# A change to a kernel

A Trainium2 kernel in raw Bass for eight cores. Each change is traced through the code before it is run; then its result is given, and at the end why.

## The inputs

From the reference program:

~~~python
kernel_name = 'mk_vit_tower_cls_d1_tok_img768_r4_4e0fca'
~~~

The reference program's inputs, by name, type and shape, before any split over the cores:

~~~text
x: float32 [64, 224, 224, 3]
cls_tok: float32 [1, 1, 192]
L0_tok_W: float32 [192, 768]
L0_tok_b: float32 [192]
L0_tok_cls_token: float32 [1, 1, 192]
L0_tok_pos_embed: float32 [1, 197, 192]
L0_attn_W_attn: float32 [192, 576]
L0_attn_b_attn: float32 [576]
L0_attn_W_proj: float32 [192, 192]
L0_attn_b_proj: float32 [192]
L0_ffn_phi: float32 [64, 16, 192]
L0_ffn_ln_g: float32 [64, 192]
L0_ffn_ln_b: float32 [64, 192]
L0_ffn_w1: float32 [64, 192, 384]
L0_ffn_b1: float32 [64, 384]
L0_ffn_w2: float32 [64, 384, 192]
L0_ffn_b2: float32 [64, 192]
~~~

## The kernel

This version passes the check below. Parts that the changes do not touch are left out, as marked.

~~~python
from contextlib import ExitStack
import concourse.bass as bass
from concourse import mybir
F32 = mybir.dt.float32
F32R = mybir.dt.float32r
ALU = mybir.AluOpType
ACT = mybir.ActivationFunctionType
AX = mybir.AxisListType
def vit_tower(
    nc: bass.Bass,
    xT_in: bass.AP,
    WT_in: bass.AP,
# ... lines 13 to 25 left out
):
    B, _, KC, TOK = xT_in.shape
    EMB = WT_in.shape[2]
    TT = TOK // 2
# ... lines 30 to 32 left out
    HG = 4
    GROUPS = HEADS // HG
    FC = 96
    NX = 2 * w12_in.shape[0]
    SJ = phiT_in.shape[2]
    SLOTS = 128 * SJ
    NPX = SLOTS // NX
# ... lines 40 to 52 left out
    REST = EMB - 128
    YW = EMB + 1
    GE = NX // SJ
    GX = 2 * GE
    WIDE = 3 * HID
    DEN_BLOCKS = (-(-2 * TOK // 32), -(-TOK // 32))
# ... lines 59 to 61 left out
    with ctx:
        def sb(name, shape, dtype=F32):
            return ctx.enter_context(nc.sbuf_tensor(name, shape, dtype))
        def sbp(phase, name, shape, dtype=F32):
            return phase.enter_context(nc.sbuf_tensor(name, shape, dtype))
        def sem(name):
            return ctx.enter_context(nc.semaphore(name))
        def wait_past(eng, signal, value):
            if value > 0:
                eng.wait_ge(signal, value)
        ctx.enter_context(nc.allow_non_contiguous_dma(reason="rows of a token's features or of a patch"))
        ct_d = nc.dram_tensor("combine_scratch", (B, 128, SJ * TOK), F32, kind="Internal").ap()
        ps = ctx.enter_context(nc.psum_tensor("ps", [128, 8, 512], F32))
        ident = sb("ident", [128, 128])
        minus_half = sb("minus_half", [128, 32])
# ... lines 77 to 83 left out
        h2_all = sb("h2_all", [TT, B, 2, EMB])
# ... lines 85 to 88 left out
        Td_all = [sb(f"Td{u}", [128, SJ, TOK]) for u in range(2)]
# ... lines 90 to 93 left out
        phase_a = ExitStack()
# ... lines 95 to 100 left out
        qk_twice = sbp(phase_a, "qk_twice", [128, 2, GROUPS, TOK])
        q_high = sbp(phase_a, "q_high", [128, GROUPS, TOK], F32R)
        xn1T = sbp(phase_a, "xn1T", [FC + 1, 2, TOK])
        bproj = sbp(phase_a, "bproj", [LOADED, EMB])
        mask = sbp(phase_a, "mask", [TT, CAUS])
        qT = sbp(phase_a, "qT", [128, GROUPS, TOK], F32R)
        k_high = sbp(phase_a, "k_high", [128, GROUPS, TOK], F32R)
        k_rest = sbp(phase_a, "k_rest", [128, GROUPS, TOK], F32R)
        S = sbp(phase_a, "S", [TT, HEADS, CAUS])
        vaug = sbp(phase_a, "vaug", [TT, 2, HEADS, 2 * HS])
# ... lines 111 to 120 stand in the diff
        mv1 = sbp(phase_a, "mv1", [TT, 2, 2])
        ve1 = sbp(phase_a, "ve1", [TT, 2])
        rs1 = sbp(phase_a, "rs1", [TT, 2])
        onT = sbp(phase_a, "onT", [128, GROUPS, TOK])
        st2 = sbp(phase_a, "st2", [TT, 2, 6])
        mv2 = sbp(phase_a, "mv2", [TT, 2, 2])
# ... lines 127 to 135 stand in the diff
        turned = [sbp(phase_a, f"turned{part}", [128, 2, blocks, 32]) for part, blocks in enumerate(DEN_BLOCKS)]
        den, rden = [t_[:, 0, :, :] for t_ in turned], [t_[:, 1, :, :] for t_ in turned]
        tok_four = turned[0][:, :, :, :].rearrange("p u b c -> p (u b c)")[:, 0:SJ // 2 * TOK].rearrange(
            "p (j t) -> p j t", j=SJ // 2)
# ... lines 140 to 142 left out
        def Td(i):
            return Td_all[i % 2]
        def xn2(i):
            return xn2_all[:, 2 * (i % 2):2 * (i % 2) + 2, :]
# ... lines 147 to 152 left out
        phi_loaded = sem("phi_loaded")
# ... lines 154 to 164 left out
        phisq_ready = sem("phisq_ready")
        phisum_ready = sem("phisum_ready")
# ... lines 167 to 173 stand in the diff
            eng.dma_start(xT, xT_in[i]).then_inc(x_loaded, 16)
        def load_w(eng, p):
# ... lines 176 to 178 left out
        def setup_sp(sp):
            for c in range(CHUNKS):
# ... lines 181 to 187 stand in the diff
            for c in range(CHUNKS):
                act.dma_start(WT[:, chunk(c), :], WT_in[:, chunk(c), :]).then_inc(first_loaded[c], 16)
# ... lines 190 to 192 left out
            for dst, src in ((gT, gT_in), (bT, bT_in), (b1T, b1T_in)):
                act.dma_start(dst[:, :, :], src).then_inc(cols_loaded, 16)
        def setup_pool(pool):
            pool.memset(ident[:, :], 0.0).then_inc(pool_set, 1)
            pool.memset(minus_half[:, :], -0.5).then_inc(pool_set, 1)
# ... lines 198 to 201 left out
            pool.affine_select(out=ident[:, :], in_=ident[:, :], compare_op=ALU.not_equal, fill=1.0,
# ... lines 203 to 206 left out
                                   pattern=[[-1, TT]], channel_multiplier=1).then_inc(mask_set, 1)
        def setup_phi_pool(pool):
# ... lines 209 to 215 stand in the diff
            dve.memset(vaug[:, :, :, :], 1.0)
            dve.memset(xn1T[FC:FC + 1, 0, :], 1.0)
            dve.memset(xn2_all[:, :, EMB:], 1.0).then_inc(dve_set, 1)
            dve.wait_ge(ident_set, 1)
            dve.tensor_reduce(parity[:, :], ident[:, :].rearrange("p (s u r) -> p s u r", s=4, u=2)[:, :, 1, :],
# ... lines 221 to 232 stand in the diff
                dve.tensor_reduce(phisum[:, c, :], phisq[:, c, :, :].rearrange("f j (p n) -> f p j n", p=NPX),
                                  AX.XY, ALU.add).then_inc(phisum_ready, 1)
            dve.wait_ge(phisum_ready, 2)
            dve.tensor_scalar(phisum[:, :, :], phisum[:, :, :], EPS_NORM, None, ALU.add).then_inc(phieps_ready, 1)
# ... lines 237 to 244 stand in the diff
        hb_ready = sem("hb_ready")
        st1_ready = sem("st1_ready")
# ... lines 247 to 276 left out
        ve2_ready = sem("ve2_ready")
        rs2_ready = sem("rs2_ready")
# ... lines 279 to 284 stand in the diff
        tfour_ready = sem("tfour_ready")
        ttwo_ready = sem("ttwo_ready")
# ... lines 287 to 308 left out
        LAST_TURN_BANK = (5, 0, 1, 2)
        def seg(bank, width=TOK):
# ... lines 311 to 322 left out
        class pe_att:
            @staticmethod
            def first_embed(pe):
                pe.wait_ge(ps_set, 1)
                for c in range(CHUNKS):
                    pe.wait_ge(first_loaded[c], 32)
                    ks = chunk(c)
                    for t in range(2):
                        for k in range(ks.start, ks.stop):
                            mm = pe.matmul(ps[0:TT, 4 + t, 0:EMB], xT[:, k, t * TT:(t + 1) * TT], WT[:, k, :],
                                           start=(k == 0), stop=(k == KC - 1))
                mm.then_inc(Z_ready, 1)
            @staticmethod
            def embed(pe, i, t):
# ... lines 337 to 342 left out
                for k in range(KC):
                    mm = pe.matmul(ps[0:TT, embed_bank(i), t * EMB:(t + 1) * EMB], xT[:, k, t * TT:(t + 1) * TT],
                                   WT[:, k, :], start=(k == 0), stop=(k == KC - 1))
                if t == 1:
                    mm.then_inc(Z_ready, 1)
            @staticmethod
            def turn(pe, i, src, bank, ready, done):
                if i == 0:
                    pe.wait_ge(ident_set, 1)
                pe.wait_ge(ready, i + 1)
                for t in range(2):
                    for c in range(2):
                        mm = pe.transpose(ps[0:FC, bank, c * TOK + t * TT:c * TOK + (t + 1) * TT],
# ... lines 356 to 361 stand in the diff
                        pe.wait_ge(wqk_loaded, 16)
                    pe.wait_ge(xn1T_copied, i + 1)
                    wait_past(pe, v_copied, i)
                o = ps[:, 4 + j // 2, (j % 2) * TOK:(j % 2 + 1) * TOK]
                for c in range(2):
                    n = FC + 1 - c
                    mm = pe.matmul(o, wqk[0:n, c, j, :], xn1T[0:n, c, :], start=(c == 0), stop=(c == 1))
                mm.then_inc(qk_ready, 1)
            @staticmethod
            def v(pe, i):
                if i == 0:
                    pe.wait_ge(wv_loaded, 16)
                for t in range(2):
                    for c in range(2):
                        n = FC + 1 - c
                        mm = pe.matmul(ps[0:TT, 4, t * EMB:(t + 1) * EMB], xn1T[0:n, c, t * TT:(t + 1) * TT],
                                       wv[0:n, c, :], start=(c == 0), stop=(c == 1))
                mm.then_inc(v_ready, 1)
            @staticmethod
            def scores(pe, i, j):
# ... lines 382 to 389 left out
                for lo, n, qs in ((0, TE, slice(0, TT)), (TE, TOK, slice(TT, TOK))):
                    for k, keys in enumerate((k_high, k_rest)):
                        for g in range(HG):
                            head = slice(32 * g, 32 * (g + 1))
                            mm = pe.matmul(ps[0:TT, g, lo:lo + n], qT[head, j, qs], keys[head, j, 0:n],
                                           start=(k == 0), stop=(k == 1))
                mm.then_inc(S_ready, 1)
            @staticmethod
            def probs_turn(pe, i, j):
# ... lines 399 to 403 left out
                for c in range(3):
                    for g in range(HG):
                        mm = pe.transpose(ps[0:TT, c, g * TT:(g + 1) * TT],
                                          S[:, HG * j + g, c * TT:(c + 1) * TT], ident[0:TT, 0:TT])
                mm.then_inc(PT_ready, 1)
            @staticmethod
            def weigh(pe, i, part, embedded):
# ... lines 411 to 417 left out
                for j in ((0, 1), (2,))[part]:
# ... lines 419 to 422 left out
                    for g in range(HG):
                        mm = pe.matmul(o[32 * g:32 * (g + 1), 1, :], vaug[:, 1, HG * j + g, :], PT[:, 2, HG * j + g, :],
                                       start=False, stop=True)
                mm.then_inc(O_ready, 1)
            @staticmethod
            def proj(pe, i):
# ... lines 429 to 431 left out
                for t in range(2):
                    for j in range(GROUPS):
                        mm = pe.matmul(ps[0:TT, proj_bank(i), t * EMB:(t + 1) * EMB], onT[:, j, t * TT:(t + 1) * TT],
                                       wproj[:, j, :], start=(j == 0), stop=(j == GROUPS - 1))
                mm.then_inc(proj_ready, 1)
        class act_att:
            @staticmethod
            def turn(act, i, dst, bank, ready, done):
# ... lines 440 to 445 stand in the diff
                    act.wait_ge(rest_sign_ready, 1)
                act.wait_ge(qk_spread, i + 1)
                wait_past(act, S_ready, i * GROUPS)
                act.activation(q_high[:, :, :], qk_twice[:, 0, :, :], ACT.Copy, scale=rest_sign[:, 0:1]
                               ).then_inc(q_high_ready, 1)
                act.activation(k_high[:, :, :], qk_twice[:, 1, :, :], ACT.Copy).then_inc(k_high_ready, 1)
            @staticmethod
            def v(act, i):
# ... lines 454 to 457 left out
                act.activation(vaug[:, :, :, 0:HS],
                               ps[0:TT, 4, 0:2 * EMB].rearrange("p (t n r) -> p t n r", t=2, r=HS),
                               ACT.Copy).then_inc(v_copied, 1)
# ... lines 461 to 469 left out
            def probs_turn(act, i, j):
# ... lines 471 to 473 left out
                act.activation(PT[:, :, HG * j:HG * (j + 1), :].rearrange("p c g t -> p c (g t)"),
                               ps[0:TT, 0:3, 0:HG * TT],
                               ACT.Copy).then_inc(PT_copied, 1)
# ... lines 477 to 486 left out
        class dve_att:
            @staticmethod
            def embed(dve, i):
# ... lines 490 to 496 left out
                dve.tensor_tensor(h[:, :, :], z, posb[0:TT, :, :], ALU.add).then_inc(h_ready, 1)
                layernorm_stats(dve, i, h, st1, mv1, h_ready, st1_ready, mv1_ready)
            @staticmethod
            def norm1(dve, i):
# ... lines 501 to 519 left out
            def k(dve, i):
                wait_past(dve, S_ready, i * GROUPS)
                dve.wait_ge(q_high_ready, i + 1)
                dve.scalar_tensor_tensor(out=qT[:, :, :], in0=qk_twice[:, 0, :, :], scalar=parity[:, 0:1],
                                         in1=q_high[:, :, :], op0=ALU.mult, op1=ALU.add).then_inc(q_split, 1)
# ... lines 525 to 528 left out
            def softmax(dve, i, j):
# ... lines 530 to 535 left out
                dve.scalar_tensor_tensor(out=s[:, :, 0:TT],
                                         in0=ps[0:TT, 0:HG, 0:TT],
                                         scalar=-SCALE, in1=mask[:, 0:TT].unsqueeze(1).broadcast_to([TT, HG, TT]),
                                         op0=ALU.mult, op1=ALU.add).then_inc(S_masked, 1)
                dve.scalar_tensor_tensor(out=s[:, :, TT:],
                                         in0=ps[0:TT, 0:HG, TE:TE + TOK],
                                         scalar=-SCALE, in1=mask[:, TT:].unsqueeze(1).broadcast_to([TT, HG, TOK]),
                                         op0=ALU.mult, op1=ALU.add).then_inc(S_masked, 1)
# ... lines 544 to 549 left out
            def weigh(dve, i, part):
                js = (slice(0, 2), slice(2, 3))[part]
                n = 2 * i + part + 1
                bank, blocks, width = weigh_bank(i, 2 * part), DEN_BLOCKS[part], (js.stop - js.start) * TOK
# ... lines 554 to 567 left out
                dve.tensor_tensor(onT[:, js, :].rearrange("p j t -> p (j t)"), ps[:, bank, 0:width],
                                  rden[part][:, :, :].rearrange("p b c -> p (b c)")[:, 0:width],
                                  ALU.mult).then_inc(onT_ready, 1)
            @staticmethod
            def resid(dve, i):
                dve.wait_ge(proj_ready, i + 1)
                dve.wait_ge(hb_ready, i + 1)
                dve.tensor_tensor(h2_all[:, i, :, :],
                                  ps[0:TT, proj_bank(i), 0:2 * EMB].rearrange("p (t e) -> p t e", t=2),
                                  hb[:, :, :], ALU.add).then_inc(h2_ready, 1)
                layernorm_stats(dve, i, h2_all[:, i, :, :], st2, mv2, h2_ready, st2_ready, mv2_ready)
            @staticmethod
            def norm2(dve, i):
                dve.wait_ge(rs2_ready, i + 1)
                wait_past(dve, Xs_ready, (i - 1) * 4)
                for t in range(2):
# ... lines 584 to 589 stand in the diff
            pool.wait_ge(ve_ready, i + 1)
            wait_past(pool, reader, i)
            pool.tensor_tensor(rs[:, :], ve[:, :], minus_half[0:TT, 0:2], ALU.pow).then_inc(rs_ready, 1)
        def logits_bank(i, k):
            return k if i == B - 1 else (6, 7, 5, 3)[k]
        def tokmax_bank(i):
            return 7 if i == B - 1 else 4 if i == B - 2 else 5
        class pe_moe:
            @staticmethod
            def logits(pe, i, k):
# ... lines 600 to 614 stand in the diff
                pe.wait_ge(tpart_ready, i + 1)
                if i < LAST:
                    pe.wait_ge(E_ready, 2 * i + 1)
                for t in range(2):
                    mm = pe.transpose(ps[0:TT, tokmax_bank(i), t * 128:(t + 1) * 128], tok_part[:, t * TT:(t + 1) * TT],
                                      ident[:, :])
                mm.then_inc(tpartT_ready, 1)
            @staticmethod
            def tokmax_spread(pe, i):
                pe.wait_ge(tdiag_ready, i + 1)
                for t in range(2):
                    mm = pe.matmul(ps[:, tokmax_bank(i), 256 + t * TT:256 + (t + 1) * TT], ones[:, :], tok_diag[:, t, :],
                                   start=True, stop=True)
                mm.then_inc(tbc_ready, 1)
            @staticmethod
            def shifted_turn(pe, i, embedded):
# ... lines 631 to 634 left out
                for t in range(2):
                    for j in range(SJ):
                        mm = pe.transpose(ps[0:TT, 4 + 2 * t + j // 4, (j % 4) * 128:(j % 4 + 1) * 128],
                                          Td(i)[:, j, t * TT:(t + 1) * TT], ident[:, :])
                    mm.then_inc(TdT_ready, 1)
            @staticmethod
            def last_turn(pe, k):
                pe.wait_ge(Td_last_ready, k + 1)
                for t in range(2):
                    for u in range(2):
                        mm = pe.transpose(ps[0:TT, LAST_TURN_BANK[k], (2 * t + u) * 128:(2 * t + u + 1) * 128],
                                          Td(LAST)[:, 2 * k + u, t * TT:(t + 1) * TT], ident[:, :])
                mm.then_inc(TdT_last_ready, 1)
            @staticmethod
            def dispatch(pe, i, k):
# ... lines 650 to 653 left out
                if k >= 2 or i == LAST:
                    pe.wait_ge(xs_ready, i * 4 + k - 1)
# ... lines 656 to 662 stand in the diff
            @staticmethod
            def logits(act, i, k):
                act.wait_ge(LT_ready, i * 4 + k + 1)
# ... lines 666 to 668 left out
                act.activation(LT(i)[:, 2 * k:2 * k + 2, :], seg(logits_bank(i, k)), ACT.Copy).then_inc(LT_copied, 1)
            @staticmethod
            def spread(act, i):
                act.wait_ge(tbc_ready, i + 1)
                wait_past(act, U_ready, i)
                act.activation(tok_bc[:, :], ps[:, tokmax_bank(i), 256:256 + TOK], ACT.Copy).then_inc(tbc_copied, 1)
# ... lines 675 to 678 left out
            @staticmethod
            def dispatch(act, i):
# ... lines 681 to 693 stand in the diff
            def rows(act, i, k):
                act.wait_ge(rz_ready, i * 4 + k + 1)
                o = seg(6 + k % 2, EMB + 1)
                for u in range(2):
# ... lines 698 to 700 left out
                    x_ = act.activation(xs[:, j, :], o[:, u, 0:EMB], ACT.Copy, scale=rz[:, j:j + 1])
                x_.then_inc(xs_ready, 1)
        SLOT_PARTS = (slice(0, SJ // 2), slice(SJ // 2, 3 * SJ // 4), slice(3 * SJ // 4, SJ))
        class dve_moe:
            @staticmethod
            def slotmax(dve, i, part):
                js = SLOT_PARTS[part]
                dve.wait_ge(LT_copied, i * 4 + 2 + part)
                dve.tensor_reduce(slot_max[:, js], LT(i)[:, js, :], AX.X, ALU.max).then_inc(smax_ready, 1)
            @staticmethod
            def shift(dve, i, part):
# ... lines 712 to 715 left out
                dve.tensor_tensor(Td(i)[:, js, :], LT(i)[:, js, :],
                                  slot_max[:, js].unsqueeze(2).broadcast_to([128, js.stop - js.start, TOK]),
                                  ALU.subtract).then_inc(Td_ready, 1)
            @staticmethod
            def last_shift(dve, k):
                js = slice(2 * k, 2 * k + 2)
                dve.wait_ge(LT_copied, LAST * 4 + k + 1)
                dve.tensor_reduce(slot_max[:, js], LT(LAST)[:, js, :], AX.X, ALU.max).then_inc(smax_last_ready, 1)
# ... lines 724 to 726 left out
                dve.tensor_tensor(Td(LAST)[:, js, :], LT(LAST)[:, js, :],
                                  slot_max[:, js].unsqueeze(2).broadcast_to([128, 2, TOK]),
                                  ALU.subtract).then_inc(Td_last_ready, 1)
            @staticmethod
            def tokpart(dve, i):
# ... lines 732 to 746 left out
            def tokmax(dve, i):
                dve.wait_ge(tpartT_ready, i + 1)
                dve.tensor_reduce(tok_max[:, :], ps[0:TT, tokmax_bank(i), 0:256].rearrange("p (t n) -> p t n", t=2), AX.X,
                                  ALU.max).then_inc(tmax_ready, 1)
                dve.wait_ge(tmax_ready, i + 1)
                for t in range(2):
                    d = dve.tensor_scalar(tok_diag[:, t, :], ident[0:TT, 0:TT], tok_max[:, t:t + 1], None,
                                          ALU.mult)
                d.then_inc(tdiag_ready, 1)
            @staticmethod
            def dispatch(dve, i, k):
# ... lines 758 to 769 stand in the diff
        ACT_EARLY = ["e.turn1", "e.squares", "e.qk"]
# ... lines 771 to 777 stand in the diff
                   "m.l3", "a.p2", "a.w0", "a.w1", "m.dturn", "m.x0", "m.x1", "a.proj", "m.x2", "m.x3", "z.turn2",
                   "z.l0", "z.l1", "m.tokmax", "z.d0", "z.l2", "z.x0", "z.d1", "m.spread", "z.l3", "z.x1", "z.d2",
                   "z.d3", "z.x2"]
# ... lines 781 to 789 stand in the diff
                        (0, "a.w1"): (7, 4), (0, "a.proj"): (0, 7)}
        def run_pe(pe, i, parts, order=PE_ORDER):
            for s in order:
# ... lines 793 to 798 left out
                if i == -1 and s == "e.turn1":
                    pe_att.first_embed(pe)
                    pe.wait_ge(ps_set, 2)
                if (i, s) in FILLED_EARLY:
                    bank, times = FILLED_EARLY[i, s]
# ... lines 804 to 815 left out
                elif s == "a.v":
                    pe_att.v(pe, i)
                elif s in ("a.s0", "a.s1", "a.s2"):
                    pe_att.scores(pe, i, int(s[3]))
                elif s in ("a.p0", "a.p1", "a.p2"):
                    pe_att.probs_turn(pe, i, int(s[3]))
                elif s in ("a.w0", "a.w1"):
                    pe_att.weigh(pe, i, int(s[3]), min(i + 2, B))
                elif s == "a.proj":
                    pe_att.proj(pe, i)
# ... lines 826 to 832 stand in the diff
                    pe_moe.tokmax_turn(pe, i - 1)
                elif s == "m.spread":
# ... lines 835 to 841 left out
        def run_act(act, i, parts, order=ACT_ORDER):
            for s in order:
# ... lines 844 to 846 left out
                    run_act(act, i - 1, "m", ["m" + s[1:]])
                if s[0] not in parts:
# ... lines 849 to 854 stand in the diff
                    wait_past(act, v_ready, i + 1)
                    act_att.turn(act, i + 1, xn1T, 5, xn1T_ready, xn1T_copied)
                elif s == "e.qk":
                    act_att.qk(act, i + 1)
                elif s == "e.v":
                    act_att.v(act, i + 1)
                elif s in ("a.s0", "a.s1", "a.s2"):
                    act_att.probs(act, i, int(s[3]))
                elif s in ("a.p0", "a.p1", "a.p2"):
# ... lines 864 to 870 stand in the diff
                    act_moe.spread(act, i - 1)
# ... lines 872 to 879 left out
        def run_dve(dve, i, parts, order=DVE_ORDER):
            for s in order:
# ... lines 882 to 893 left out
                elif s == "e.norm1":
                    dve_att.norm1(dve, i + 1)
                elif s in ("e.spread0", "e.spread1"):
                    dve_att.spread(dve, i + 1, int(s[8]))
                elif s == "e.k":
                    dve_att.k(dve, i + 1)
                elif s in ("a.s0", "a.s1", "a.s2"):
                    dve_att.softmax(dve, i, int(s[3]))
                elif s in ("a.weigh0", "a.weigh1"):
                    dve_att.weigh(dve, i, int(s[7]))
                elif s == "a.proj":
# ... lines 905 to 910 stand in the diff
                    dve_moe.tokpart(dve, i - 1)
                elif s == "m.tokmax":
                    dve_moe.tokmax(dve, i - 1)
                elif s in ("m.c0", "m.c1", "m.c2", "m.c3"):
                    dve_moe.last_shift(dve, int(s[3]))
                elif s in ("m.shift1", "m.shift2"):
# ... lines 917 to 919 left out
        def pool_combine(pool, i):
# ... lines 921 to 926 left out
            for j in range(0, SJ, 2):
                u_ = pool.tensor_tensor(Td(i)[:, j:j + 2, :], LT(i)[:, j:j + 2, :],
                                        tok_bc[:, :].unsqueeze(1).broadcast_to([128, 2, TOK]),
                                        ALU.subtract)
            u_.then_inc(U_ready, 1)
        def pool_shift(pool, i):
# ... lines 933 to 936 left out
            pool.tensor_tensor(Td(i)[:, js, :], LT(i)[:, js, :],
                               slot_max[:, js].unsqueeze(2).broadcast_to([128, js.stop - js.start, TOK]),
                               ALU.subtract).then_inc(Td_first_ready, 1)
# ... lines 940 to 945 stand in the diff
                    pool_combine(pool, i - 1)
            if "e" in parts:
# ... lines 948 to 950 left out
                pool.tensor_tensor(hb[:, :, :], h[:, :, :],
                                   bproj[0:TT, :].unsqueeze(1).broadcast_to([TT, 2, EMB]),
                                   ALU.add).then_inc(hb_ready, 1)
            if "a" in parts:
                pool_rstd(pool, i, mv2, ve2, rs2, mv2_ready, ve2_ready, rs2_ready, xn2_ready)
# ... lines 956 to 1031 left out
        class pe_expert:
            @staticmethod
            def turn(pe, p):
                pe.wait_ge(ehn_ready, 2 * (p + 1))
                wait_past(pe, ehT_ready, p - 1)
                e = 2 * p % GX
                for c in range(3):
                    mm = pe.transpose(ps[:, turn_bank(p), c * 128:(c + 1) * 128],
                                      ein[2 * p // GX][:, e * EMB + c * 128:e * EMB + (c + 1) * 128], ident[:, :])
                mm.then_inc(eh_turned, 1)
# ... lines 1042 to 1047 left out
            def hidden_wide(pe, p, first):
                w, x = ew1[p % NW], ehT[p % NT]
                for u in range(2):
                    for m in range(HC):
                        mm = pe.matmul(ps[:, hidden_bank(p, u), m * 128:(m + 1) * 128],
                                       w[:, 2 * u, m * 128:(m + 1) * 128], x[:, 2 * u, :],
                                       start=(first and m == 0), stop=(not first and m == HC - 1))
                if not first:
                    mm.then_inc(H_ready, 1)
            @staticmethod
            def hidden_halves(pe, p, first):
                w, x = ew1[p % NW], ehT[p % NT]
                for m in range(HC):
                    for u in range(2):
                        half = slice(u * REST, (u + 1) * REST)
                        mm = pe.matmul(ps[:, hidden_bank(p, u), m * 128:(m + 1) * 128],
                                       w[half, 1, m * 128:(m + 1) * 128], x[half, 1, :],
                                       start=(first and m == 0), stop=(not first and m == HC - 1))
                if not first:
                    mm.then_inc(H_ready, 1)
            @staticmethod
            def outputs(pe, p):
# ... lines 1070 to 1075 left out
                for u in range(2):
                    for c in range(HC):
                        mm = pe.matmul(ps[:, out_bank(p), u * EMB:(u + 1) * EMB], hid[p % 2][:, u, c, :],
                                       ew2[p % NW][:, u, c, :], start=(c == 0), stop=(c == HC - 1))
                mm.then_inc(Y_ready, 1)
# ... lines 1081 to 1090 left out
        class dve_expert:
# ... lines 1092 to 1104 left out
            def norm(dve, n):
                dve.wait_ge(ers_ready, next(g for g, ns in enumerate(BATCHES) if n in ns) + 1)
                dve.tensor_scalar(rows(n), rows(n), emv[:, n, 0:1], ers[:, n:n + 1], ALU.subtract,
                                  ALU.mult).then_inc(ehn_ready, 1)
# ... lines 1109 to 1133 left out
            def bias(dve, j):
                if j % 2 == 0:
                    for u in range(NY):
                        dve.wait_ge(ys_moved[u], (j // 2 + 1) * (GE // NY) * 16)
# ... lines 1138 to 1140 left out
                dve.tensor_tensor(y, y, b2q[:, j, :].unsqueeze(1).broadcast_to([128, B, EMB]), ALU.add).then_inc(biased, 1)
        def pool_rstd_rows(pool, g):
            ns = slice(BATCHES[g].start, BATCHES[g].stop)
            pool.wait_ge(emv_ready, g + 1)
            pool.tensor_tensor(eve[:, ns], emv[:, ns, 1], eps_ln[:, 0:len(BATCHES[g])], ALU.add).then_inc(eve_ready, 1)
            pool.wait_ge(eve_ready, g + 1)
            pool.tensor_tensor(ers[:, ns], eve[:, ns], minus_half[:, 0:len(BATCHES[g])], ALU.pow).then_inc(ers_ready, 1)
        def combine_pe(pe, n, i, js):
            for t in range(2):
                for j in js:
                    if t == 0:
                        pe.wait_ge(biased, j + 1)
                    mm = pe.matmul(ps[0:TT, combine_bank(n) + t, 0:YW], CT_all[i][:, j, t * TT:(t + 1) * TT],
                                   cys[j // 2][:, i, j % 2, :], start=(j == 0), stop=(j == SJ - 1))
            if js.stop == SJ:
                mm.then_inc(comb_ready, 1)
# ... lines 1157 to 1339 left out
HALF = 96
ROWS = 128
LOADED = 112
def lay_out(inputs):
# ... lines 1344 to 1348 left out
    emb = inputs['L0_tok_W'].shape[0]
    experts, npx, _ = inputs['L0_ffn_phi'].shape
    hid = inputs['L0_ffn_w1'].shape[2]
    per_group = ROWS // npx
    groups = experts // per_group
# ... lines 1354 to 1366 left out
        return in_full(np.concatenate([w, np.concatenate([first, np.zeros_like(first)], axis=1)], axis=0))
    def in_full(a):
        return np.pad(a, [(0, LOADED - a.shape[0])] + [(0, 0)] * (a.ndim - 1))
    pos = np.pad(np.asarray(inputs['L0_tok_pos_embed'])[0], ((1, 0), (0, 0)))
    tok = np.concatenate([np.asarray(inputs['cls_tok'])[0], np.asarray(inputs['L0_tok_cls_token'])[0],
                          np.tile(np.asarray(inputs['L0_tok_b'])[None, :], (side * side, 1))], axis=0)
    by_half = [in_full(a.reshape(2, half, emb).transpose(1, 0, 2)) for a in (pos, tok)]
    wp = np.asarray(inputs['L0_attn_W_proj']).reshape(3, 4, emb // 12, emb)
    wp = np.pad(wp, ((0, 0), (0, 0), (0, ROWS // 4 - emb // 12), (0, 0))).reshape(3, ROWS, emb).transpose(1, 0, 2)
    bqk = np.asarray(inputs['L0_attn_b_attn'])[blocks]
    bv = np.asarray(inputs['L0_attn_b_attn'])[2 * emb:]
# ... lines 1378 to 1383 stand in the diff
        'tok': by_half[1],
        'Wqk': with_bias(columns(wa[:, blocks].T, HALF), bqk).reshape(LOADED, emb // HALF, 3, ROWS),
# ... lines 1386 to 1394 stand in the diff
        'b1T': columns(inputs['L0_ffn_b1'], ROWS),
        'b2': np.tile(b2.reshape(per_group, groups, emb), (npx, 1, 1)),
    }
    per = images // CORES
    xs = [np.ascontiguousarray(xT[c * per:(c + 1) * per]) for c in range(CORES)]
    return xs, {k: np.ascontiguousarray(v) for k, v in shared.items()}
def kernel(**inputs):
    import numpy as np
# ... lines 1403 to 1407 left out
    emb = shared['WT'].shape[2]
# ... lines 1409 to 1417 left out
~~~

## The check

Each version is built for the chip and then run in the instruction-level simulator with its race detector on. The run must end, and the outputs must be finite and agree with the reference within bounds. A version can fail by a data race, a semaphore race, a deadlock, NaN or inf, wrong values, a read of memory that it has not written, or a refusal by the build. The simulator fills memory that was never written with NaN and refuses most reads of bytes that still belong to an earlier tile. The race detector takes semaphore waits and drains, with what follows from them, as order. Queue order serves between TensorE's matmuls and transposes, except in the row-tile case below; on another engine it does not order a compute instruction's write after an earlier compute instruction's read, whatever the distance. It also counts as data races, when nothing orders them, two engines on one PSUM bank and 32-partition quadrant, reads included; two matmuls from different row tiles of one tiling mode into one bank and quadrant; and two Pool instructions in which different Q7 cores both read or both write the same 16 partitions, the cores being counted from each operand's start partition. A wait on an engine's compute instruction covers its earlier compute instructions. Most reads of SBUF or PSUM bytes last written under another tensor's name are refused, padding included.

## Change 1, to the kernel above

~~~diff
--- before.py
+++ after.py
@@ -111,10 +111,14 @@
         PT = sbp(phase_a, "PT", [TT, 3, HEADS, TT])
         wproj = sbp(phase_a, "wproj", [128, GROUPS, EMB])
         mn = sbp(phase_a, "mn", [TT, 2, HEADS])
-        phiT = sbp(phase_a, "phiT", [FC, 2, SJ, 128])
+        phiT = sbp(phase_a, "phiT", [128, SJ, 128])
+        phi_high = sbp(phase_a, "phi_high", [128, SJ, 128], F32R)
+        phi_rest = sbp(phase_a, "phi_rest", [128, SJ, 128], F32R)
+        half_sign = sbp(phase_a, "half_sign", [128, 1])
+        upper = sbp(phase_a, "upper", [128, 1])
         rest_sign = sbp(phase_a, "rest_sign", [128, 1])
-        phisum = sbp(phase_a, "phisum", [FC, 2, NPX])
-        phirs = sbp(phase_a, "phirs", [FC, 2, NPX])
+        phisum = sbp(phase_a, "phisum", [128, 2, NPX])
+        phirs = sbp(phase_a, "phirs", [128, 2, NPX])
         parity = sbp(phase_a, "parity", [128, 1])
         hb = sbp(phase_a, "hb", [TT, 2, EMB])
         st1 = sbp(phase_a, "st1", [TT, 2, 6])
@@ -127,9 +131,11 @@
         ve2 = sbp(phase_a, "ve2", [TT, 2])
         rs2 = sbp(phase_a, "rs2", [TT, 2])
         xn2_all = sbp(phase_a, "xn2", [TT, 4, EMB + 1])
-        xn2T = sbp(phase_a, "xn2T", [FC, 2, TOK])
+        xn2T = sbp(phase_a, "xn2T", [128, TOK])
+        xn2_high = sbp(phase_a, "xn2_high", [128, TOK], F32R)
+        xn2_rest = sbp(phase_a, "xn2_rest", [128, TOK], F32R)
         slot_max = sbp(phase_a, "slot_max", [128, SJ])
-        E = sbp(phase_a, "E", [TT, 2, SLOTS])
+        E = sbp(phase_a, "E", [128, 2, SLOTS])
         rz = sbp(phase_a, "rz", [128, SJ])
         xT = wbuf[0][:, 0:KC * TOK].rearrange("p (k t) -> p k t", k=KC)
         WT = wbuf[0][:, KC * TOK:KC * (TOK + EMB)].rearrange("p (k e) -> p k e", k=KC)
@@ -167,7 +173,13 @@
         phieps_ready = sem("phieps_ready")
         phirs_ready = sem("phirs_ready")
         phin_ready = sem("phin_ready")
-        phisq = E[0:FC, :, :].rearrange("p c (j q) -> p c j q", j=SJ)
+        phi_high_ready = sem("phi_high_ready")
+        phi_split = sem("phi_split")
+        upper_ready = sem("upper_ready")
+        half_sign_ready = sem("half_sign_ready")
+        phisq = E[:, :, :].rearrange("p c (j q) -> p c j q", j=SJ)
+        phi_twice = Td_all[0][:, :, :].rearrange("p j t -> p (j t)")[:, 0:SLOTS].rearrange("p (j q) -> p j q", j=SJ)
+        phi_parts = (phiT[:, :, :], phi_twice)
         posadd = xn1[:, :, :]
         def load_x(eng, i):
             eng.wait_ge(Z_ready, i)
@@ -181,7 +193,8 @@
                 sp.dma_start(xT[:, chunk(c), :], xT_in[0, :, chunk(c), :]).then_inc(first_loaded[c], 16)
             sp.dma_start(posb[:, :, :], pos_in).then_inc(pos_loaded, 16)
             sp.dma_start(wqk[:, :, :, :], Wqk_in).then_inc(wqk_loaded, 16)
-            sp.dma_start(phiT[:, :, :, :], phiT_in).then_inc(phi_loaded, 16)
+            for c in range(2):
+                sp.dma_start(phi_parts[c], phiT_in[:, c, :, :]).then_inc(phi_loaded, 16)
             sp.dma_start(wproj[:, :, :], W_proj).then_inc(wproj_loaded, 16)
             load_x(sp, 1)
         def setup_act(act):
@@ -209,7 +222,7 @@
             pool.wait_ge(phieps_ready, 1)
             pool.tensor_tensor(phirs[:, :, :].rearrange("f c p -> f (c p)"),
                                phisum[:, :, :].rearrange("f c p -> f (c p)"),
-                               minus_half[0:FC, :], ALU.pow).then_inc(phirs_ready, 1)
+                               minus_half[:, :], ALU.pow).then_inc(phirs_ready, 1)
         def setup_dve(dve):
             dve.memset(ps[:, 0:5, 192:512], 1.0).then_inc(ps_set, 1)
             dve.memset(ps[:, 6:8, 192:448], 1.0).then_inc(ps_set, 1)
@@ -221,12 +234,21 @@
                               AX.XY, ALU.add).then_inc(parity_ready, 1)
             dve.wait_ge(parity_ready, 1)
             dve.tensor_scalar(rest_sign[:, :], parity[:, :], -2.0, 1.0, ALU.mult, ALU.add).then_inc(rest_sign_ready, 1)
+            dve.tensor_reduce(upper[:, :], ident[:, 64:128], AX.X, ALU.add).then_inc(upper_ready, 1)
+            dve.wait_ge(upper_ready, 1)
+            dve.tensor_scalar(half_sign[:, :], upper[:, :], -2.0, 1.0, ALU.mult, ALU.add).then_inc(half_sign_ready, 1)
             dve.wait_ge(pos_loaded, 32)
             dve.tensor_tensor(posb[0:TT, :, :], posb[0:TT, :, :], posadd[0:TT, :, :], ALU.add).then_inc(posb_ready, 1)
         def setup_norms_act(act):
-            act.wait_ge(phi_loaded, 16)
+            act.wait_ge(phi_loaded, 32)
             for c in range(2):
-                act.activation(phisq[:, c, :, :], phiT[:, c, :, :], ACT.Square).then_inc(phisq_ready, 1)
+                act.activation(phisq[:, c, :, :], phi_parts[c], ACT.Square).then_inc(phisq_ready, 1)
+        def setup_phi_act(act):
+            act.wait_ge(phin_ready, 2)
+            act.activation(phi_high[:, :, :], phi_twice, ACT.Copy).then_inc(phi_high_ready, 1)
+        def setup_phi_rest(pool):
+            pool.wait_ge(phi_high_ready, 1)
+            pool.tensor_tensor(phi_rest[:, :, :], phi_twice, phi_high[:, :, :], ALU.subtract).then_inc(phi_split, 1)
         def setup_norms_dve(dve):
             dve.wait_ge(phisq_ready, 2)
             for c in range(2):
@@ -237,8 +259,8 @@
         def setup_phi_dve(dve):
             dve.wait_ge(phirs_ready, 1)
             for c in range(2):
-                v_ = phiT[:, c, :, :].rearrange("f j (p n) -> f j p n", p=NPX)
-                dve.tensor_tensor(v_, v_, phirs[:, c, :].unsqueeze(1).unsqueeze(3).broadcast_to([FC, SJ, NPX, GE]),
+                v_ = phi_parts[c].rearrange("f j (p n) -> f j p n", p=NPX)
+                dve.tensor_tensor(v_, v_, phirs[:, c, :].unsqueeze(1).unsqueeze(3).broadcast_to([128, SJ, NPX, GE]),
                                   ALU.mult).then_inc(phin_ready, 1)
         Z_ready = sem("Z_ready")
         h_ready = sem("h_ready")
@@ -279,6 +301,8 @@
         xn2_ready = sem("xn2_ready")
         xn2T_ready = sem("xn2T_ready")
         xn2T_copied = sem("xn2T_copied")
+        xn2_high_ready = sem("xn2_high_ready")
+        xn2_split = sem("xn2_split")
         LT_ready = sem("LT_ready")
         LT_copied = sem("LT_copied")
         smax_ready = sem("smax_ready")
@@ -356,6 +380,16 @@
                                           src[0:TT, t, c * FC:(c + 1) * FC], ident[0:TT, 0:TT])
                 mm.then_inc(done, 1)
             @staticmethod
+            def turn2(pe, i, bank):
+                pe.wait_ge(xn2_ready, i + 1)
+                for t in range(2):
+                    for c in range(2):
+                        src = xn2(i)[:, t, 0:128]
+                        if c == 1:
+                            src = xn2(i)[:, t, 128:EMB].unsqueeze(1).broadcast_to([TT, 2, REST])
+                        mm = pe.transpose(ps[:, bank, c * TOK + t * TT:c * TOK + (t + 1) * TT], src, ident[0:TT, 0:TT])
+                mm.then_inc(xn2T_ready, 1)
+            @staticmethod
             def qk(pe, i, j):
                 if j == 0:
                     if i == 0:
@@ -440,6 +474,14 @@
                 act.wait_ge(ready, i + 1)
                 act.activation(dst[0:FC, :, :], ps[0:FC, bank, 0:2 * TOK].rearrange("p (c t) -> p c t", c=2),
                                ACT.Copy).then_inc(done, 1)
+            @staticmethod
+            def turn2(act, i, bank):
+                if i == 0:
+                    act.wait_ge(half_sign_ready, 1)
+                act.wait_ge(xn2T_ready, i + 1)
+                act.activation(xn2_high[:, :], ps[:, bank, TOK:2 * TOK], ACT.Copy, scale=half_sign[:, 0:1]
+                               ).then_inc(xn2_high_ready, 1)
+                act.activation(xn2T[:, :], ps[:, bank, 0:TOK], ACT.Copy).then_inc(xn2T_copied, 1)
             @staticmethod
             def qk(act, i):
                 if i == 0:
@@ -584,6 +626,12 @@
                     s_ = dve.tensor_scalar(xn2(i)[:, t, 0:EMB], h2_all[:, i, t, :], mv2[:, t, 0:1], rs2[:, t:t + 1],
                                            ALU.subtract, ALU.mult)
                 s_.then_inc(xn2_ready, 1)
+            @staticmethod
+            def rest2(dve, i):
+                wait_past(dve, LT_ready, i * 4)
+                dve.wait_ge(xn2_high_ready, i + 1)
+                dve.scalar_tensor_tensor(out=xn2_rest[:, :], in0=ps[:, 5, TOK:2 * TOK], scalar=upper[:, 0:1],
+                                         in1=xn2_high[:, :], op0=ALU.mult, op1=ALU.add).then_inc(xn2_split, 1)
         def pool_rstd(pool, i, mv, ve, rs, mv_ready, ve_ready, rs_ready, reader):
             pool.wait_ge(mv_ready, i + 1)
             pool.tensor_tensor(ve[:, :], mv[:, :, 1], eps_ln[0:TT, 0:2], ALU.add).then_inc(ve_ready, 1)
@@ -600,15 +648,18 @@
                 if k == 0:
                     if i == 0:
                         pe.wait_ge(phin_ready, 2)
+                        pe.wait_ge(phi_split, 1)
                     pe.wait_ge(xn2T_copied, i + 1)
+                    pe.wait_ge(xn2_split, i + 1)
                     if i < B - 1:
                         wait_past(pe, xs_ready, i * 4)
                 if k == 3 and i < LAST:
                     pe.wait_ge(S_masked, (i + 2) * GROUPS * 2)
                 for j in (2 * k, 2 * k + 1):
-                    for c in range(2):
-                        mm = pe.matmul(ps[:, logits_bank(i, k), (j % 2) * TOK:(j % 2 + 1) * TOK], phiT[:, c, j, :],
-                                       xn2T[:, c, :], start=(c == 0), stop=(c == 1))
+                    o = ps[:, logits_bank(i, k), (j % 2) * TOK:(j % 2 + 1) * TOK]
+                    pe.matmul(o, phiT[:, j, :], xn2T[:, :], start=True, stop=False)
+                    pe.matmul(o, phi_high[:, j, :], xn2_rest[:, :], start=False, stop=False)
+                    mm = pe.matmul(o, phi_rest[:, j, :], xn2_rest[:, :], start=False, stop=True)
                 mm.then_inc(LT_ready, 1)
             @staticmethod
             def tokmax_turn(pe, i):
@@ -656,7 +707,7 @@
                 for j in (2 * k, 2 * k + 1):
                     for t in range(2):
                         mm = pe.matmul(ps[:, 6 + k % 2, (j % 2) * (EMB + 1):(j % 2 + 1) * (EMB + 1)],
-                                       E[:, t, j * 128:(j + 1) * 128], xn2(i)[:, t, :],
+                                       E[0:TT, t, j * 128:(j + 1) * 128], xn2(i)[:, t, :],
                                        start=(t == 0), stop=(t == 1))
                 mm.then_inc(Xs_ready, 1)
         class act_moe:
@@ -681,13 +732,13 @@
                 wait_past(act, Xs_ready, i * 4)
                 for t in range(2):
                     act.wait_ge(TdT_ready, 2 * i + t + 1)
-                    act.activation(E[:, t, :], ps[0:TT, 4 + 2 * t:6 + 2 * t, :].rearrange("p k n -> p (k n)"),
+                    act.activation(E[0:TT, t, :], ps[0:TT, 4 + 2 * t:6 + 2 * t, :].rearrange("p k n -> p (k n)"),
                                    ACT.Exp).then_inc(E_ready, 1)
             @staticmethod
             def last_dispatch(act, k):
                 act.wait_ge(TdT_last_ready, k + 1)
                 act.wait_ge(Xs_ready, LAST * 4)
-                act.activation(E[:, :, 2 * k * 128:2 * (k + 1) * 128],
+                act.activation(E[0:TT, :, 2 * k * 128:2 * (k + 1) * 128],
                                ps[0:TT, LAST_TURN_BANK[k], :].rearrange("p (t n) -> p t n", t=2),
                                ACT.Exp).then_inc(E_last_ready, 1)
             @staticmethod
@@ -758,12 +809,12 @@
                 n = i * 4 + k + 1
                 dve.wait_ge(Xs_ready, n)
                 dve.reciprocal(rz[:, 2 * k:2 * k + 2], seg(6 + k % 2, EMB + 1)[:, :, EMB]).then_inc(rz_ready, 1)
-        PE_ORDER = ["a.s0", "a.v", "n.x3", "a.s1", "e.embed0", "e.embed1", "m.turn2", "a.s2", "m.l0", "m.l1", "m.l2",
+        PE_ORDER = ["a.s0", "a.v", "n.x3", "a.s1", "e.embed0", "m.turn2", "e.embed1", "a.s2", "m.l0", "m.l1", "m.l2",
                     "a.p0", "e.turn1", "m.l3", "e.q0", "e.q1", "e.q2", "a.p1", "m.dturn", "a.w0", "a.p2", "m.tokmax",
                     "m.x0", "a.w1", "m.x1", "m.spread", "a.proj", "m.x2"]
         ACT_ORDER = ["a.s0", "m.turn2", "a.s1", "m.l0", "m.l1", "m.l2", "a.p0", "e.turn1", "m.l3", "a.s2", "a.p1",
                      "m.dturn", "a.p2", "e.qk", "m.spread", "m.x0", "m.x1", "m.x2", "e.v", "m.combine", "m.x3"]
-        DVE_ORDER = ["a.s0", "n.x3", "a.s1", "m.norm2", "e.embed", "a.s2", "e.norm1", "m.slot0", "m.slot1", "m.shift1",
+        DVE_ORDER = ["a.s0", "n.x3", "m.norm2", "a.s1", "m.rest2", "e.embed", "a.s2", "e.norm1", "m.slot0", "m.slot1", "m.shift1",
                      "m.slot2", "m.shift2", "e.spread0", "e.spread1", "m.tokpart", "a.weigh0", "m.tokmax", "a.weigh1",
                      "m.x0", "e.k", "a.proj", "m.x1", "m.x2"]
         PE_EARLY = ["e.turn1", "e.q0", "e.q1", "e.q2"]
@@ -771,7 +822,7 @@
         DVE_EARLY = ["e.embed", "e.norm1", "e.spread0", "e.spread1", "e.squares", "e.k"]
         PE_FIRST = ["e.embed0", "e.embed1", "a.s0", "a.v", "a.s1", "a.s2", "a.p0", "e.turn1", "a.p1", "e.q0", "e.q1",
                     "a.w0", "e.q2", "a.p2", "a.w1", "a.proj"]
-        ACT_FIRST = ["a.s0", "a.s1", "a.p0", "a.v", "e.turn1", "a.p1", "a.s2", "a.p2", "e.qk", "e.v"]
+        ACT_FIRST = ["a.s0", "a.s1", "a.p0", "a.v", "e.turn1", "a.p1", "a.s2", "a.p2", "e.qk", "e.phi", "e.v"]
         DVE_FIRST = ["e.embed", "a.s0", "a.s1", "a.s2", "e.norm1", "e.phi", "a.weigh0", "e.spread0", "e.spread1",
                      "a.weigh1", "e.k", "a.proj"]
         PE_LAST = ["a.s0", "a.v", "n.x3", "a.s1", "m.turn2", "a.s2", "m.l0", "a.p0", "m.l1", "a.p1", "m.l2",
@@ -781,9 +832,9 @@
         ACT_LAST = ["a.s0", "m.turn2", "a.s1", "m.l0", "a.p0", "a.s2", "m.l1", "a.p1",
                     "m.l2", "m.l3", "a.p2", "m.dturn", "m.x0", "m.x1", "m.x2", "z.turn2", "m.x3", "z.l0", "z.l1",
                     "z.d0", "z.l2", "z.x0", "z.d1", "m.spread", "z.l3", "z.x1", "z.d2", "z.d3", "z.x2", "z.x3"]
-        DVE_LAST = ["a.s0", "n.x3", "m.norm2", "a.s1", "a.s2", "m.slot0", "m.slot1", "m.shift1", "m.slot2",
+        DVE_LAST = ["a.s0", "n.x3", "m.norm2", "a.s1", "m.rest2", "a.s2", "m.slot0", "m.slot1", "m.shift1", "m.slot2",
                     "m.shift2", "a.weigh0", "a.weigh1", "m.x0", "m.x1", "a.proj", "m.x2", "z.norm2", "m.x3",
-                    "m.tokpart", "z.c0", "z.c1", "m.tokmax", "z.c2", "z.x0", "z.c3", "z.x1"]
+                    "z.rest2", "m.tokpart", "z.c0", "z.c1", "m.tokmax", "z.c2", "z.x0", "z.c3", "z.x1"]
         FILLED = {"m.turn2": 2, "a.s2": 3, "m.l0": 5}
         FILLED_EARLY = {(-1, "e.turn1"): (7, 12), (-1, "e.q0"): (7, 4), (0, "e.embed0"): (7, 3), (0, "a.s1"): (7, 5),
                         (0, "a.s2"): (7, 8), (0, "a.p0"): (7, 8), (0, "e.turn1"): (7, 4), (0, "a.p2"): (7, 3),
@@ -826,7 +877,7 @@
                 elif s == "m.turn2":
                     if i < B:
                         wait_past(pe, tbc_copied, i - 1)
-                    pe_att.turn(pe, i - 1, xn2(i - 1), 5, xn2_ready, xn2T_ready)
+                    pe_att.turn2(pe, i - 1, 5)
                 elif s[:3] == "m.l":
                     pe_moe.logits(pe, i - 1, int(s[3]))
                 elif s == "m.tokmax":
@@ -849,6 +900,8 @@
                     continue
                 if s == "e.squares":
                     setup_norms_act(act)
+                elif s == "e.phi":
+                    setup_phi_act(act)
                 elif s == "a.v":
                     act_att.v(act, i)
                 elif s == "e.turn1":
@@ -864,7 +917,7 @@
                     act_att.probs_turn(act, i, int(s[3]))
                 elif s == "m.turn2":
                     wait_past(act, LT_ready, (i - 1) * 4)
-                    act_att.turn(act, i - 1, xn2T, 5, xn2T_ready, xn2T_copied)
+                    act_att.turn2(act, i - 1, 5)
                 elif s[:3] == "m.l":
                     act_moe.logits(act, i - 1, int(s[3]))
                 elif s == "m.spread":
@@ -905,6 +958,8 @@
                     dve_att.resid(dve, i)
                 elif s == "m.norm2":
                     dve_att.norm2(dve, i - 1)
+                elif s == "m.rest2":
+                    dve_att.rest2(dve, i - 1)
                 elif s in ("m.slot0", "m.slot1", "m.slot2"):
                     dve_moe.slotmax(dve, i - 1, int(s[6]))
                 elif s == "m.tokpart":
@@ -940,6 +995,8 @@
         def run_pool(pool, i, parts):
             if "e" in parts:
                 pool_rstd(pool, i + 1, mv1, ve1, rs1, mv1_ready, ve1_ready, rs1_ready, xn1_ready)
+            if i == 0:
+                setup_phi_rest(pool)
             if "m" in parts:
                 pool_shift(pool, i - 1)
                 if i < LAST:
@@ -1378,6 +1435,8 @@
     w1 = np.asarray(inputs['L0_ffn_w1']).reshape(-1, 3, ROWS, hid).transpose(0, 2, 1, 3)
     w2 = np.asarray(inputs['L0_ffn_w2']).reshape(experts // 2, 2, hid // ROWS, ROWS, emb).transpose(0, 3, 1, 2, 4)
     b2 = np.asarray(inputs['L0_ffn_b2']).reshape(groups // 2, per_group, 2, emb).transpose(1, 0, 2, 3)
+    phi = np.asarray(inputs['L0_ffn_phi']).reshape(groups // 2, per_group, 2, npx, emb)
+    phi = phi.transpose(4, 0, 2, 3, 1).reshape(emb, groups, ROWS)
     shared = {
         'WT': columns(inputs['L0_tok_W'], ROWS),
         'pos': by_half[0],
@@ -1386,9 +1445,7 @@
         'Wv': with_bias(columns(wa[:, 2 * emb:].T, HALF), bv),
         'W_proj': wp,
         'b_proj': in_full(np.tile(np.asarray(inputs['L0_attn_b_proj'])[None, :], (half, 1))),
-        'phiT': np.asarray(inputs['L0_ffn_phi']).reshape(groups // 2, per_group, 2, npx, emb // HALF, HALF
-                                                         ).transpose(5, 4, 0, 2, 3, 1).reshape(
-                                                             HALF, emb // HALF, groups, ROWS),
+        'phiT': np.stack([phi[:ROWS], np.concatenate([phi[ROWS:], phi[ROWS:]], axis=0)], axis=1),
         'gT': np.asarray(inputs['L0_ffn_ln_g']).reshape(-1, 3, ROWS).transpose(2, 1, 0),
         'bT': np.asarray(inputs['L0_ffn_ln_b']).reshape(-1, 3, ROWS).transpose(2, 1, 0),
         'w12': np.concatenate([w1.reshape(experts // 2, ROWS, -1), w2.reshape(experts // 2, ROWS, -1)], axis=2),
~~~

### Trace

1. Hunks in order.
   - Declarations: `phiT` becomes [128, SJ, 128]. New are F32R `phi_high` and `phi_rest`, `half_sign` and `upper`. `phisum`/`phirs` and `E` widen to 128 partitions, `xn2T` becomes [128, TOK], and F32R `xn2_high` and `xn2_rest` appear.
   - Semaphores: `phi_high_ready`, `phi_split`, `upper_ready`, `half_sign_ready`. `phi_twice` is a view of `Td_all[0]`.
   - Setup: two phi DMAs; `minus_half[:, :]`; `upper` and `half_sign` on Vector; squares wait for 32; new `setup_phi_act` and `setup_phi_rest`; scaling over `phi_parts`.
   - `xn2_high_ready` and `xn2_split`; Tensor `turn2` (bank 5), Scalar `turn2` (bank 5), Vector `rest2` (bank 5).
   - `logits` does three matmuls per slot group. `E` is sliced to `0:TT` in dispatch.
   - Orders: `m.turn2` ahead of `e.embed1`, `m.norm2` ahead of `a.s1`, `m.rest2`/`z.rest2`, and `e.phi` in `ACT_FIRST`. The runners dispatch them; `run_pool` calls `setup_phi_rest` at i == 0.
   - Host: `phiT` is stacked, with the 64 tail features doubled.

2. Shapes. `emb // HALF` halves of 96 with c in range(2) give EMB = 192, so REST = 64. Part 0 of the host array is [128, groups, 128]. Part 1 stacks 64 + 64 rows, again 128. Stacking on axis 1 gives [128, 2, SJ, 128], so `phiT_in[:, c, :, :]` fits, and `SJ = phiT_in.shape[2]` still names the groups. The old `minus_half[0:FC, :]` met a (c p) view of 2·NPX elements, hence NPX = 16, and 128 partitions of `minus_half` exist. This closes.

3. Does `phi_twice` fit in Td0? It takes SLOTS = 128·SJ elements out of SJ·TOK, so TOK must be at least 128. The line computing the patch side is left out; a TOK of 128 or more would satisfy it. The printed lines do not contradict this.

4. Arithmetic. `upper` sums `ident[:, 64:128]`: 0 for partitions 0 to 63, 1 above. `half_sign` is 1 − 2·upper, so +1 below and −1 above. `xn2_high` is round(x) below and −round(x) above. `rest2` gives upper·x + xn2_high: x_high below, x − x_high above. The contraction of `phi_high` with it is phi_high·(x_high + x_low). The contraction of `phi_rest` adds (phi − phi_high)·x. Together with the first 128 features in fp32, that is the wanted sum. Flags are start on the first and stop on the third, one group at a time per column range. The value logic holds.

5. Setup order. Both phi DMAs increment `phi_loaded`; `act.wait_ge(phi_loaded, 32)` needs the full total, so no partial count can pass. `setup_phi_act` waits `phin_ready` 2, the scaling of both parts. Pool waits `phi_high_ready` 1 and reads SBUF only. `rest_sign`-style constants: Vector waits `upper_ready` before reading `upper`, and Scalar waits `half_sign_ready` at i == 0.

6. Is Td0 overwritten by the first shift while phi is still read? Logits of image 0 wait `phin_ready` 2 and `phi_split` 1. The shift of image 0 needs `LT_copied`, which follows `LT_ready`. `phi_split` follows Pool's read and, through `phi_high_ready`, Scalar's. Td0 is free by then. The first exponential into `E` follows the same chain, after the reductions of `phisq`.

7. Tensor `turn2`. For c = 0 the source is [TT, 128] into 128 partitions. For c = 1 the source is [TT, 2, 64] with step 0 over 2 copies, 128 columns in all, a legal free pattern in principle; dim 0 steps one row. Whether the builder wants a two-dimensional source cannot be settled from the printed lines. The two transposes per t write columns t·TT and TOK + t·TT of bank 5.

8. Bank 5 readers after `xn2T_ready`. Scalar issues:
   `act.activation(xn2_high[:, :], ps[:, bank, TOK:2 * TOK], ...).then_inc(xn2_high_ready, 1)`
   then
   `act.activation(xn2T[:, :], ps[:, bank, 0:TOK], ACT.Copy).then_inc(xn2T_copied, 1)`.
   Vector's `rest2` reads `ps[:, 5, TOK:2 * TOK]` after `dve.wait_ge(xn2_high_ready, i + 1)`. For image 0, `xn2_high_ready` reaches 1 when the first activation ends. That releases Vector, while Scalar goes on with its second read of bank 5, all 128 partitions. Is there another wait ordering them? `wait_past(dve, LT_ready, i * 4)` is empty at i = 0, and at i = 1 asks for 4, the logits of image 0, which says nothing of the second activation for image 1. `xn2T_copied` is waited on by logits on the Tensor engine only.

9. Could an earlier Vector wait cover it? In `DVE_ORDER`, `m.rest2` follows `a.s1`, whose scores stand before `m.turn2` in `PE_ORDER`, so their `S_ready` predates the transposes. In `ACT_ORDER`, `m.turn2` stands before `a.s1`, but `rest2` waits on no result of Scalar's `a.s1`. The opposite order, Scalar's second read after `rest2`, would need Scalar to wait `xn2_split`, and `turn2` on Scalar has no such wait. Logits wait on both `xn2T_copied` and `xn2_split`, which joins the two afterwards and does not order them against each other. The columns 0:TOK and TOK:2·TOK are disjoint, but both lie in one 2 KiB bank. The Trainium skill (PSUM page) says that a ScalarE read and a VectorE read of one bank and quadrant collide even at disjoint columns. The pair is unordered for each image.

10. Does the sibling pattern differ? Attention's `k` reads `qk_twice` in SBUF after `q_high_ready`, where a second Scalar read is harmless. Here the source is PSUM, so the analogy does not save `rest2`.

11. Reuse. Scalar's next write of `xn2_high` follows `wait_past(act, LT_ready, (i - 1) * 4)`, and those logits waited on `xn2_split`; this covers Vector's prior read. Vector's rewrite of `xn2_rest` has the `LT_ready` wait. The next Tensor write to bank 5 (`e.turn1`) stands after `m.l0`, which waited on both readers.

12. Deadlock. Vector `m.norm2` needs Pool's rstd of the previous image and earlier Xs; `n.x3` stands before `a.s1` on the Tensor queue. Scalar `m.turn2` needs Tensor `m.turn2`, which comes after `a.s1` and `e.embed0`. Vector issues `a.s1` before `m.rest2`, so `a.s1` does not wait for the turn. Pool at i = 0 waits for `e.phi`, after `e.qk`, whose inputs come from work not behind that Pool call. No cycle shows.

13. Space: phi grows from 8192 to 12288 bytes per partition, and `xn2T` with its companions by a few hundred. The total cannot be formed.

14. Weighing: the unordered Scalar and Vector reads of bank 5 are certain in the semaphore graph for the first image already. The builder's view of the broadcast transpose source and the unseen space total are only possible refusals. The forecast is a PSUM bank conflict, reported as a data race, between Scalar's `xn2T` copy and Vector's `rest2`.

Verdict before the run: it fails with a data race (chance of passing: 6 in 100).

### Result

The version was refused by the build.

~~~text
AssertionError: matmul: the stationary operand (lhsT) lowers to [[772, 99], [0, 2], [1, 64]], which must be a [K, M] pattern with exactly one free dimension (got 3 dims including the partition dim); slice or rearrange lhsT so its free dims merge (the compiler back end: "RHS AP can only have one free dimension")
  line 1283, in _: all_turns(pe, run_pe, ([PE_EARLY], [PE_FIRST], [PE_LAST]))
  line 1028, in all_turns: run(eng, i, "aem")
  line 880, in run_pe: pe_att.turn2(pe, i - 1, 5)
  line 390, in turn2: mm = pe.transpose(ps[:, bank, c * TOK + t * TT:c * TOK + (t + 1) * TT], src, ident[0:TT, 0:TT])
~~~

## Trying a fix

Step 7 left open whether the build takes this source; the message settles it. The refused stationary operand is `src` in Tensor `turn2` at c == 1. In [[772, 99], [0, 2], [1, 64]], 772 is the row of `xn2_all`, 4 * (EMB + 1) = 4 * 193; 99 is TT, 2 with step 0 the copies made by `broadcast_to`, 64 is REST. Step 0 cannot merge with step 1, so two free dimensions remain. A repair must still place the tail features on both partition halves of bank 5: two transposes of the plain [TT, REST] slice, to partitions 0 to 63 and 64 to 127. No other printed transpose broadcasts its source. Hidden behind the refusal, step 8's bank 5 conflict needs Scalar's `xn2T` copy ahead of `xn2_high`, so that `xn2_high_ready` covers both reads.

~~~diff
--- before.py
+++ after.py
@@ -384,9 +384,9 @@
                 pe.wait_ge(xn2_ready, i + 1)
                 for t in range(2):
-                    for c in range(2):
-                        src = xn2(i)[:, t, 0:128]
-                        if c == 1:
-                            src = xn2(i)[:, t, 128:EMB].unsqueeze(1).broadcast_to([TT, 2, REST])
-                        mm = pe.transpose(ps[:, bank, c * TOK + t * TT:c * TOK + (t + 1) * TT], src, ident[0:TT, 0:TT])
+                    for c, out_rows, feats in ((0, slice(0, 128), slice(0, 128)),
+                                               (1, slice(0, REST), slice(128, EMB)),
+                                               (1, slice(REST, 2 * REST), slice(128, EMB))):
+                        mm = pe.transpose(ps[out_rows, bank, c * TOK + t * TT:c * TOK + (t + 1) * TT],
+                                          xn2(i)[:, t, feats], ident[0:TT, 0:TT])
                 mm.then_inc(xn2T_ready, 1)
             @staticmethod
@@ -480,7 +480,7 @@
                     act.wait_ge(half_sign_ready, 1)
                 act.wait_ge(xn2T_ready, i + 1)
+                act.activation(xn2T[:, :], ps[:, bank, 0:TOK], ACT.Copy).then_inc(xn2T_copied, 1)
                 act.activation(xn2_high[:, :], ps[:, bank, TOK:2 * TOK], ACT.Copy, scale=half_sign[:, 0:1]
                                ).then_inc(xn2_high_ready, 1)
-                act.activation(xn2T[:, :], ps[:, bank, 0:TOK], ACT.Copy).then_inc(xn2T_copied, 1)
             @staticmethod
             def qk(act, i):
~~~

Every source now has one free dimension. The 64-partition outputs start at 0 and 64 and share one row tile, as the narrower outputs of `weigh` do, and the last transpose still carries the only increment, so counts stay. With the copies swapped, Vector starts on bank 5 after both Scalar reads. No space is added. The remaining risk is a fault in left-out waits or banks, or in the moved `m.turn2`, that the refusal hid; a pass is more likely than not. Chance of passing: 73 in 100.

The patched version was refused by the build.

~~~text
DOES NOT COMPILE: (Matmult: I-621)Source Kernel "kernel:"File "kernel.py",line 389 [INTERNAL_ERROR] [NCC_IBIR151] PSUM partition on transpose matrix multiplication outputs must be 0, got partition 64 instead!
[cut]
~~~

### A second try, on top of the first

The run shows that the first fault is gone: the build no longer objects to a stationary pattern. The patch itself fell short, because its second tail transpose brought a new refusal. The message, cut within its call stack, names kernel line 389 and says that a transpose output must start at partition 0, and got 64. That 64 is the start of `slice(REST, 2 * REST)` with REST = 64; the other two outputs start at 0. An ordinary matmul with the identity gives the same src.T, and `weigh` already writes ordinary matmul outputs at partitions 32 * g. So only the upper copy becomes `pe.matmul` with start and stop set; the columns and the one increment stay. Its start flag clears written bits in bank 5, where no sum is open. No other printed transpose has an output start above partition 0.

~~~diff
--- before.py
+++ after.py
@@ -384,9 +384,9 @@
                 pe.wait_ge(xn2_ready, i + 1)
                 for t in range(2):
-                    for c, out_rows, feats in ((0, slice(0, 128), slice(0, 128)),
-                                               (1, slice(0, REST), slice(128, EMB)),
-                                               (1, slice(REST, 2 * REST), slice(128, EMB))):
-                        mm = pe.transpose(ps[out_rows, bank, c * TOK + t * TT:c * TOK + (t + 1) * TT],
-                                          xn2(i)[:, t, feats], ident[0:TT, 0:TT])
+                    pe.transpose(ps[:, bank, t * TT:(t + 1) * TT], xn2(i)[:, t, 0:128], ident[0:TT, 0:TT])
+                    tail = xn2(i)[:, t, 128:EMB]
+                    pe.transpose(ps[0:REST, bank, TOK + t * TT:TOK + (t + 1) * TT], tail, ident[0:TT, 0:TT])
+                    mm = pe.matmul(ps[REST:2 * REST, bank, TOK + t * TT:TOK + (t + 1) * TT], tail,
+                                   ident[0:TT, 0:TT], start=True, stop=True)
                 mm.then_inc(xn2T_ready, 1)
             @staticmethod
~~~

Both transposes now start at partition 0, and the output at 64 comes from an ordinary matmul, so the named rule no longer applies. Operands are the same 99 rows of `tail` and `ident`, all written; the product with ones and zeros should keep the values within the bounds. The last matmul completes after the earlier Tensor instructions, so one increment covers them. What weighs against a pass is that the schedule, waits and bank choices have not yet been run. Chance of passing: 77 in 100.

The patched version passed the check.

The build accepts the last patch, and the check confirms orders and values together. It cures the fault: the doubled tail stays, the price being one more Tensor instruction per t. The swap was never tested alone. "needs Scalar's `xn2T` copy ahead" is too strong: a wait on `xn2T_copied` in `rest2` would also order the reads. The patched version was not run on a chip.

## Why change 1 failed

The compiler's rule, quoted in the first message, allows a stationary operand outside DoubleRow one free dimension, and two like these merge only when the outer step equals the inner step times the inner count. A copy step of 0 never does so here. Before the change, `turn` took plain slices of FC adjacent features and wrote from partition 0, so it met this rule and the second message's rule on transpose outputs.

On a chip. The build refuses this version, so no program exists and nothing reaches a chip.

The trace in hindsight. Step 7 had the line in hand and wrote that the source is "a legal free pattern in principle" and that the builder's view "cannot be settled". It counted 128 columns but never asked whether the two free dimensions reduce to one. The printed code gave a hint: stationary operands such as `src[0:TT, t, c * FC:(c + 1) * FC]` and `Td(i)[:, j, t * TT:(t + 1) * TT]` keep one free dimension, while broadcasts go to Vector or Pool. Step 14 named the pattern only as a possible refusal and ranked a data race above it, although a refusal comes before any simulation.

Steps 8 and 9 found a real gap in the code: of this image's Scalar work `rest2` waits only for `xn2_high_ready`, while Scalar still has its `xn2T` read of bank 5 to do. Calling it certain was right for the wait graph, but no run shows a report, since no version that still had the gap got past the build. The patched version closes it by putting the `xn2T` copy first, so that the same wait covers both reads.

Step 3 left TOK open; the message's 99 partitions give TOK = 2 · 99 = 198, so `phi_twice` fits. Step 11 names `e.turn1` as the next Tensor write to bank 5, which is false in `PE_ORDER`: `logits_bank` returns 5 for k = 2 on every image but the last, so `m.l2` writes that bank before `e.turn1`. It too stands after `m.l0`, so the step's conclusion about reuse holds.

To carry over. When a change feeds a broadcast or stepped view to a TensorE transpose or as a matmul's stationary operand, write out its [step, count] pairs and check that the free dimensions merge into one, and check at which partition a TensorE transpose's output starts, before looking for races.
